# A change to a kernel

A Trainium2 kernel in raw Bass. Each change is traced through the code before it is run; then its result is given, and at the end why.

## The inputs

The reference program's inputs, by name, type and shape:

~~~text
x: float32 [8, 128, 128]
ctx_768: float32 [8, 128, 96]
mask_BxS_bf1: bool [8, 128]
mask_BxS2_bf1: bool [8, 128]
mask_BxS2_bk0: bool [8, 128]
L0_attn_Wq: float32 [128, 1024]
L0_attn_Wk: float32 [128, 1024]
L0_attn_Wv: float32 [128, 1024]
L0_attn_Wo: float32 [1024, 128]
L0_xattn_Wq: float32 [128, 512]
L0_xattn_Wk: float32 [96, 512]
L0_xattn_Wv: float32 [96, 512]
L0_xattn_Wout: float32 [512, 128]
L0_xattn_bout: float32 [128]
L0_ffn_router_w: float32 [8, 128]
L0_ffn_w1: float32 [8, 128, 512]
L0_ffn_b1: float32 [8, 512]
L0_ffn_w2: float32 [8, 512, 128]
L0_ffn_b2: float32 [8, 128]
L1_attn_Wq: float32 [16, 128, 64]
L1_attn_Wk: float32 [16, 128, 64]
L1_attn_Wv: float32 [16, 128, 64]
L1_attn_proj_w: float32 [128, 1024]
L1_attn_proj_b: float32 [128]
L1_xattn_Wq: float32 [128, 128]
L1_xattn_Wk: float32 [96, 128]
L1_xattn_Wv: float32 [96, 128]
L1_xattn_W_film_in: float32 [128, 256]
L1_xattn_b_film_in: float32 [256]
L1_xattn_W_film_out: float32 [128, 256]
L1_xattn_b_film_out: float32 [256]
L1_xattn_g_norm_in: float32 [128]
L1_xattn_b_norm_in: float32 [128]
L1_xattn_g_norm_out: float32 [128]
L1_xattn_b_norm_out: float32 [128]
L1_xattn_g_ffn: float32 [128]
L1_xattn_b_ffn: float32 [128]
L1_xattn_W1: float32 [128, 512]
L1_xattn_b1: float32 [512]
L1_xattn_W2: float32 [512, 128]
L1_xattn_b2: float32 [128]
L1_xattn_log_dt: float32 [128]
L1_xattn_A_re: float32 [128, 64]
L1_xattn_A_im: float32 [128, 64]
L1_xattn_C_re: float32 [128, 64]
L1_xattn_C_im: float32 [128, 64]
L1_xattn_D_skip: float32 [128]
L1_xattn_mod_gate: float32 []
L1_ffn_wqkv: float32 [2, 128, 1536]
L1_ffn_q_scale: float32 [2, 64]
L1_ffn_k_scale: float32 [2, 64]
L1_ffn_wo: float32 [2, 512, 128]
L1_ffn_ln_g: float32 [2, 128]
L1_ffn_ln_b: float32 [2, 128]
L1_ffn_w1: float32 [2, 128, 682]
L1_ffn_b1: float32 [2, 682]
L1_ffn_w2: float32 [2, 341, 128]
L1_ffn_b2: float32 [2, 128]
L2_attn_Wq: float32 [128, 128]
L2_attn_bq: float32 [128]
L2_attn_Wk: float32 [128, 128]
L2_attn_bk: float32 [128]
L2_attn_Wv: float32 [128, 128]
L2_attn_bv: float32 [128]
L2_attn_Wo: float32 [128, 128]
L2_attn_bo: float32 [128]
L2_attn_rel_k_emb: float32 [257, 8]
L2_attn_rel_v_emb: float32 [257, 8]
L2_xattn_Wq: float32 [128, 128]
L2_xattn_Wk: float32 [96, 128]
L2_xattn_Wv: float32 [96, 128]
L2_xattn_Wo: float32 [128, 128]
L2_ffn_gate_w: float32 [128, 8]
L2_ffn_w1: float32 [8, 128, 512]
L2_ffn_w2: float32 [8, 512, 128]
L3_attn_Wq_down: float32 [128, 1024]
L3_attn_Wk_down: float32 [128, 1024]
L3_attn_Wv_down: float32 [128, 1024]
L3_attn_Wq_up_c: float32 [64, 4]
L3_attn_Wq_up_e: float32 [64, 4]
L3_attn_Wk_up_c: float32 [64, 4]
L3_attn_Wk_up_e: float32 [64, 4]
L3_attn_Wv_up: float32 [64, 8]
L3_attn_Wc: float32 [128, 128]
L3_xattn_ln_x_g: float32 [96]
L3_xattn_ln_x_b: float32 [96]
L3_xattn_ln_l_g: float32 [128]
L3_xattn_ln_l_b: float32 [128]
L3_xattn_qn_g: float32 [64]
L3_xattn_kn_g: float32 [64]
L3_xattn_Wq: float32 [128, 128]
L3_xattn_Wkv: float32 [256, 96]
L3_xattn_Wlkv: float32 [256, 128]
L3_xattn_Wo: float32 [128, 128]
L3_xattn_bo: float32 [128]
L3_ffn_w_g: float32 [128, 8]
L3_ffn_c_fc: float32 [8, 128, 512]
L3_ffn_c_proj: float32 [8, 512, 128]
~~~

## The kernel

This version passes the check below. Parts that the changes do not touch are left out, as marked.

~~~python
import itertools
from contextlib import ExitStack
import numpy as np
import concourse.bass as bass
from concourse import mybir
LAYERS = (0, 1, 2, 3, 4, 5, 6, 7, 8, 9, 10, 11)
ALU = mybir.AluOpType
ACT = mybir.ActivationFunctionType
F32 = mybir.dt.float32
BF16 = mybir.dt.bfloat16
AX_X = mybir.AxisListType.X
ds = bass.ds
P = 128
# ... lines 14 to 47 left out
class Core:
# ... lines 49 to 67 left out
    def take_masks(self, dve):
        dve.wait_ge(self.inputs_loaded, 64)
        self.nc.vector.tensor_copy(self.text_on[:, :], self.text_bytes[:, :])
        self.nc.vector.tensor_scalar(self.key_bias[:, :], self.mask_bytes[:, 0:B * P], 1.0, FAR, ALU.subtract, ALU.mult)
# ... lines 72 to 77 stand in the diff
        m = Marks(self.ln_sem[engine], names, self.ln_passed[engine])
        self.ln_passed[engine] += len(m.names)
# ... lines 80 to 93 left out
def for_heads(bias, n=4):
    return bias.unsqueeze(1).broadcast_to([bias.shape[0], n, bias.shape[1]])
def layer_l0_xattn(core, tag, w):
    nc, ps, norm = core.nc, core.ps, NormInBlock(core)
    H, K = 8, 64
    CH = H * K // P
    S_BANKS, T_BANKS, F_BANKS, O_BANKS = (0, 1), (2, 3), (4, 5), (6, 7)
# ... lines 101 to 112 left out
        core.count(n) for n in (
            "ones_set", "x_out", "x_biased", "bank_filled", "bank_emptied", "attn_scores", "attn_tops", "attn_shifted",
            "attn_turned", "attn_exped", "attn_valued", "attn_inverse", "attn_normed", "attn_added"))
# ... lines 116 to 126 left out
    with nc.Block(tag, no_gpsimd_drain=True) as block:
        @block.gpsimd
        def _(pool):
# ... lines 130 to 133 left out
            for h in range(2):
                pool.wait_ge(norm.xn.sem, norm.batch(norm.xn, B // 2 * (h + 1) - 1))
                xs = core.x[:, B // 2 * h:B // 2 * (h + 1), :]
                nc.gpsimd.tensor_tensor(xs, xs, bo.unsqueeze(1).broadcast_to([P, B // 2, D]), ALU.add) \
# ... lines 138 to 140 left out
        def _(pe):
# ... lines 142 to 163 left out
            for fill in first:
                if fill == ("v", 0):
                    norm.pe(pe, 0, O_BANKS[0])
# ... lines 167 to 169 left out
            norm.pe(pe, 1, O_BANKS[1])
            for n in TURNS:
                if 0 <= n < B:
                    for par in range(2):
# ... lines 174 to 176 left out
                        for i in range(CH):
                            t = nc.tensor.transpose(ps[T_BANKS[par]][:, i * P:(i + 1) * P],
                                                    shift[:, par, i * P:(i + 1) * P], core.ident[:, :])
# ... lines 180 to 221 left out
        def _(act):
# ... lines 223 to 237 left out
            for fill in first:
                if fill == ("q", 0, 0):
                    act.wait_ge(norm.turned.sem, norm.half(norm.turned, 0))
                    nc.scalar.copy(core.xnT[:, half(0)], ps[O_BANKS[0]][:, :]).then_inc(x_out.sem, x_out.up())
# ... lines 242 to 253 left out
        def _(dve):
# ... lines 255 to 257 left out
            nc.vector.tensor_copy(core.xnT[:, half(1)], ps[O_BANKS[1]][:, :]).then_inc(x_out.sem, x_out.up())
# ... lines 259 to 296 left out
class NormInBlock:
    EVENTS = ("stats", "aggr", "eps", "rstd", "xn", "turned")
    def __init__(self, core, src=None, out=None, earlier=None):
        self.core, self.nc = core, core.nc
# ... lines 301 to 310 left out
        nc, core, half = self.nc, self.core, B // 2
# ... lines 312 to 321 left out
        core, half = self.core, B // 2
# ... lines 323 to 333 left out
        core, half = self.core, B // 2
# ... lines 335 to 338 left out
    def pe(self, pe, h, bank):
        for b in range(B // 2 * h, B // 2 * (h + 1)):
            pe.wait_ge(self.xn.sem, self.batch(self.xn, b))
            t = self.nc.tensor.transpose(self.core.ps[bank][:, b % 4 * P:(b % 4 + 1) * P], self.out[:, b, :],
                                         self.core.ident[:, :])
        t.then_inc(self.turned.sem, self.turned.up())
class SmallHeads:
# ... lines 346 to 348 left out
    def __init__(self, core, c, wo, more=None, o=None):
        self.core, self.nc, self.wo = core, core.nc, wo
# ... lines 351 to 382 left out
    def pe_masks(self, pe, p, bias):
        for n in (2 * p, 2 * p + 1):
            on, mask = bias(p // 2, n % 4)
            self.nc.tensor.matmul(self.by_head(self.core.ps[n % 4][:, :]), on, mask, start=True, stop=False)
    def pe_turn(self, pe, p):
        for n in (2 * p, 2 * p + 1):
# ... lines 389 to 391 left out
            for i in range(4):
                t = self.nc.tensor.transpose(self.core.ps[4 + n % 2][:, i * P:(i + 1) * P],
                                             self.shift[:, n % 4, i * P:(i + 1) * P], self.core.ident[:, :])
# ... lines 395 to 407 left out
    def pe_back(self, pe, b, bank):
        for j in range(4):
            t = self.nc.tensor.transpose(self.core.ps[bank][:, j * P:(j + 1) * P],
                                         self.oT[:, j * P:(j + 1) * P], self.core.ident[:, :])
        t.then_inc(self.back.sem, self.back.up())
    def pe_turn_out(self, pe, b, bank):
        self.nc.tensor.transpose(self.core.ps[bank][:, 0:P], self.o_of(b).rearrange("p h d -> p (h d)"),
                                 self.core.ident[:, :]).then_inc(self.turned_out.sem, self.turned_out.up())
    def pe_project(self, pe, b, bank):
# ... lines 417 to 424 stand in the diff
                pe.wait_ge(self.normed.sem, self.normed.at((p - 4) // 2))
                self.pe_turn_out(pe, (p - 4) // 2, 7)
            if p + 2 < self.STEPS:
                before_scores(p + 2)
                self.pe_free(pe, p + 2)
                self.pe_masks(pe, p + 2, bias)
                self.pe_products(pe, p + 2, False, True)
            if p % 2 and 0 <= (p - 3) // 2 < B:
                b = (p - 3) // 2
                pe.wait_ge(self.outs.sem, self.outs.at(b))
                if b > 0:
                    pe.wait_ge(self.added.sem, self.added.at(b - 1))
                self.pe_back(pe, b, 7)
            if 1 <= p <= self.STEPS:
                self.pe_values(pe, p - 1)
            if p % 2 == 0 and 0 <= (p - 4) // 2 < B:
                self.pe_project(pe, (p - 4) // 2, 7)
# ... lines 442 to 446 left out
    def dve_shift(self, dve, p):
        for n in (2 * p, 2 * p + 1):
            dve.wait_ge(self.tops.sem, self.tops.at(n))
            self.nc.vector.tensor_tensor(self.by_head(self.shift[:, n % 4, :]), self.by_head(self.core.ps[n % 4][:, :]),
                                         self.top[:, n % 4, :].unsqueeze(2).broadcast_to([P, 4, P]), ALU.add) \
                .then_inc(self.shifted.sem, self.shifted.up())
    def dve_norm(self, dve, b, bank):
# ... lines 454 to 457 left out
        self.nc.vector.tensor_tensor(self.o_of(b), o[:, :, 0:8],
                                     self.inv[:, b % 2, :].unsqueeze(2).broadcast_to([P, 16, 8]), ALU.mult) \
# ... lines 460 to 496 left out
def layer_l2_xattn(core, tag, w):
    nc, ps, norm = core.nc, core.ps, NormInBlock(core)
# ... lines 499 to 503 left out
        core.count(n) for n in ("ones_set", "keys_made", "values_made", "keys_out", "keys_read",
                                                "keys_out1", "values_out", "x_out", "queries_made", "queries_out"))
    half = lambda h: slice(h * BANK, h * BANK + BANK)
    made = lambda bank: ps[bank][:, :].rearrange("p (b h d) -> p b h d", b=4, h=16)
    with nc.Block(tag, no_gpsimd_drain=True) as block:
# ... lines 509 to 518 left out
        def _(pe):
# ... lines 520 to 534 left out
            def before_scores(p):
# ... lines 536 to 539 left out
                    pe.wait_ge(values_out.sem, values_out.at(1))
                if p == 8:
                    pe.wait_ge(keys_out1.sem, keys_out1.at(3))
# ... lines 543 to 549 stand in the diff
            act.wait_ge(*core.w_loaded[tag])
            act.wait_ge(keys_made.sem, keys_made.at(0))
            for i in range(4):
# ... lines 553 to 576 left out
def layer_l3_attn(core, tag, w):
    nc, ps, norm = core.nc, core.ps, NormInBlock(core)
# ... lines 579 to 586 left out
    (ones_set, eff_made, eff_out, x_out, made, rotated, k_summed, q_summed, keys_out, values_made, values_out) = (
        core.count(n) for n in ("ones_set", "eff_made", "eff_out", "x_out", "made", "rotated",
                                                "k_summed", "q_summed", "keys_out", "values_made", "values_out"))
    half = lambda h: slice(h * BANK, h * BANK + BANK)
    ORDER = (("k", eff_k[:, 0, :]), ("ks", eff_k[:, 1, :]), ("q", eff_q[:, 0, :]), ("qs", eff_q[:, 1, :]))
    with nc.Block(tag, no_gpsimd_drain=True) as block:
# ... lines 593 to 605 left out
        def _(pe):
# ... lines 607 to 633 left out
            def before_scores(p):
# ... lines 635 to 637 left out
                    pe.wait_ge(rotated.sem, rotated.at(3))
                if p in (0, 8):
# ... lines 640 to 646 stand in the diff
            act.wait_ge(*core.w_loaded[tag])
            for n, eff in enumerate((eff_q, eff_k)):
# ... lines 649 to 668 left out
        def _(dve):
# ... lines 670 to 673 left out
            def rotate(h):
                for n, (name, table) in enumerate((("k", cos), ("ks", sin), ("q", cos), ("qs", sin))):
                    dve.wait_ge(made.sem, made.at(4 * h + n))
                    nc.vector.tensor_tensor(rope[name][:, half(h)].rearrange("p (b t) -> p b t", t=P),
                                            ps[4 * h + n][:, :].rearrange("p (b t) -> p b t", t=P),
                                            table.unsqueeze(1).broadcast_to([P, 4, P]), ALU.mult) \
# ... lines 680 to 696 left out
        self.core, self.nc, self.tag = core, core.nc, tag
# ... lines 698 to 700 left out
        self.picks, self.before = [c.take(B, 8) for _ in range(2)], [c.take(B, 8) for _ in range(2)]
# ... lines 702 to 708 left out
    def pe(self, pe):
        for b in range(B):
            mm = self.nc.tensor.matmul(self.scores()[:, b * 8:(b + 1) * 8], self.core.xnT[:, b * P:(b + 1) * P], self.wr,
                                       start=True, stop=True)
        mm.then_inc(self.scored.sem, self.scored.up())
# ... lines 714 to 825 left out
def mixture(core, tag, c, w1, w2, act_func, route, aside=None):
    nc, ps, x, norm = core.nc, core.ps, core.x, NormInBlock(core)
# ... lines 828 to 830 left out
    UP_BANKS, Y_BANKS = (0, 1, 2, 3), (4, 5, 6)
# ... lines 832 to 837 left out
    with nc.Block(tag, no_gpsimd_drain=True) as block:
# ... lines 839 to 855 left out
        def _(pe):
            def up(u):
# ... lines 858 to 860 left out
                for i in range(HC):
                    if u > 0:
                        pe.wait_ge(up_out.sem, up_out.at((u - 1) * HC + i))
                    nc.tensor.matmul(ps[UP_BANKS[i]][:, :], wa[e % 2][:, i * P:(i + 1) * P], core.xnT[:, half(h)],
                                     start=True, stop=True).then_inc(up_made.sem, up_made.up())
            def down(u):
# ... lines 867 to 870 left out
                for t in range(4):
                    for i in range(HC):
# ... lines 873 to 878 stand in the diff
            pe.wait_ge(x_out.sem, x_out.at(1))
            route.pe(pe)
            for u in range(UNITS + 1):
                if u < UNITS:
                    up(u)
                if u == COUNTS_AT:
# ... lines 885 to 890 stand in the diff
            act.wait_ge(norm.turned.sem, norm.half(norm.turned, 0))
            nc.scalar.copy(core.xnT[:, half(0)], ps[Y_BANKS[0]][:, :]).then_inc(x_out.sem, x_out.up())
            route.act(act)
            core.load_table(act_func)
            for u in range(UNITS):
                if u >= 2:
                    act.wait_ge(down_made.sem, down_made.at(u - 2))
                for i in range(HC):
                    act.wait_ge(up_made.sem, up_made.at(u * HC + i))
                    nc.scalar.activation(hT[u % 2][:, i, :], ps[UP_BANKS[i]][:, :], act_func) \
# ... lines 901 to 927 left out
def over_experts(col):
    return col.unsqueeze(2).broadcast_to([P, B, 8])
# ... lines 930 to 955 left out
def layer_l3_ffn(core, tag, w, w1, w2):
    nc, ps, x, norm = core.nc, core.ps, core.x, NormInBlock(core)
# ... lines 958 to 965 left out
    UP_BANKS, Y_BANKS = (0, 1, 2, 3), (4, 5, 6)
# ... lines 967 to 970 left out
    made, back = [c.take(3, D) for _ in range(FIRST, LAST)], c.take(2 * B, D)
# ... lines 972 to 982 left out
    with nc.Block(tag, no_gpsimd_drain=True) as block:
# ... lines 984 to 1030 left out
        def _(pe):
            def up(j):
# ... lines 1033 to 1035 left out
                for i in range(HC):
                    if j > 0:
                        pe.wait_ge(up_out.sem, up_out.at((j - 1) * HC + i))
                    nc.tensor.matmul(ps[UP_BANKS[i]][:, 0:N(j)], wa[:, e, i * P:(i + 1) * P], tokens,
# ... lines 1040 to 1051 left out
            def turn(g):
# ... lines 1053 to 1057 left out
                else:
                    pe.wait_ge(emptied.sem, emptied.at(0))
# ... lines 1060 to 1065 stand in the diff
            pe.wait_ge(x_out.sem, x_out.at(1))
            route.pe(pe)
            for j in range(A):
# ... lines 1069 to 1086 left out
        def _(act):
# ... lines 1088 to 1097 left out
            for j in range(len(jobs)):
# ... lines 1099 to 1105 left out
                for i in range(HC):
                    act.wait_ge(up_made.sem, up_made.at(j * HC + i))
                    nc.scalar.activation(hT[j % 2][:, i, 0:N(j)], ps[UP_BANKS[i]][:, 0:N(j)], ACT.Gelu) \
# ... lines 1109 to 1166 left out
def layer_l0_ffn(core, tag, w, w1, w2):
    nc, ps, norm = core.nc, core.ps, NormInBlock(core)
# ... lines 1169 to 1182 left out
    UP_BANKS, DOWN_BANKS, TURN_BANK, OUT_BANKS = (0, 1, 2), (3, 4), 5, (6, 7)
# ... lines 1184 to 1187 left out
        core.count(n) for n in (
            "route_chain", "route_logits", "route_shifted", "route_exp", "route_by_token", "route_by_expert",
            "route_chosen", "route_gates", "route_picks", "route_counts", "x_out", "rows_loaded", "attn_tops",
            "attn_shifted", "attn_scores", "qk_out", "attn_projected", "attn_exped", "attn_valued", "attn_outs",
            "bank_filled", "bank_emptied", "attn_turned", "attn_added"))
# ... lines 1193 to 1196 left out
    with nc.Block(tag, no_gpsimd_drain=True) as block:
# ... lines 1198 to 1206 left out
        def _(pool):
            for h in range(2):
                norm.pool(pool, h)
            pool.wait_ge(weighed.sem, weighed.at(3))
# ... lines 1211 to 1223 stand in the diff
            nc.tensor.matmul(ps[3][:, 0:64], tri, flat(mask), start=True, stop=True).then_inc(counted.sem, counted.up())
            for b in range(B):
# ... lines 1226 to 1229 left out
                nc.tensor.matmul(ps[UP_BANKS[b % 3]][:, 0:E * CAP], core.xn[:, b, :],
# ... lines 1231 to 1235 left out
            def turn(task):
# ... lines 1237 to 1245 left out
                for i in range(4):
                    src = (scored if kind == "given" else yT)[:, 4 * h + i, first:last, :].rearrange("p e c -> p (e c)")
                    t = nc.tensor.transpose(ps[TURN_BANK][0:CAP * (last - first), i * P:(i + 1) * P], src,
                                            core.ident[:, :])
                t.then_inc(filled.sem, filled.up())
            for e in range(E + 3):
                if e < E:
                    for i in range(HC):
# ... lines 1254 to 1256 left out
                        nc.tensor.matmul(ps[UP_BANKS[m % 3]][:, 0:N], wa[:, e, i * P:(i + 1) * P],
# ... lines 1258 to 1281 left out
        def _(act):
# ... lines 1283 to 1288 left out
            for b in range(B):
                act.wait_ge(gathered.sem, gathered.at(b))
                nc.scalar.copy(taken[:, :, b, :], ps[UP_BANKS[b % 3]][:, 0:E * CAP].rearrange("p (e c) -> p e c", e=E)) \
                    .then_inc(copied.sem, copied.up())
            for e in range(E):
                if e >= 2:
                    act.wait_ge(down.sem, down.at(e - 2))
                for i in range(HC):
                    m = HC * e + i
                    act.wait_ge(up.sem, up.at(m))
                    nc.scalar.activation(hT[e % 2][:, i, :], ps[UP_BANKS[m % 3]][:, 0:N], ACT.Gelu,
                                         bias=b1[:, e, i:i + 1]).then_inc(gelu.sem, gelu.up())
        @block.vector
        def _(dve):
# ... lines 1303 to 1323 left out
            spread_out = lambda a, n: flat(a)[:, by_two(n)].unsqueeze(2).broadcast_to([P, 2 * E, CAP])
# ... lines 1325 to 1356 left out
def layer_l0_attn(core, tag, w):
    nc, ps, norm = core.nc, core.ps, NormInBlock(core)
# ... lines 1359 to 1361 left out
    both = c.take(2 * CH, D)
    ek, ekT, us, gg, mm = c.take(CH, P), c.take(CH * P), c.take(CH * P), c.take(CH, D), c.take(D)
    top, tot, inv = c.take(2, CH), c.take(2, CH), c.take(2, CH)
    K_BANKS, T_BANKS, U_BANKS, G_BANKS = (0, 1), (2, 3), (4, 5), (6, 7)
# ... lines 1366 to 1370 left out
        core.count(n) for n in (
            "x_out", "keys_out1", "keys_out", "keys_made", "attn_tops", "attn_exped", "attn_turned", "qk_out",
            "exped_left", "queries_made", "queries_out", "attn_shifted", "attn_scores", "attn_inverse", "attn_normed",
            "attn_valued", "attn_outs", "attn_projected", "attn_added"))
    with nc.Block(tag, no_gpsimd_drain=True) as block:
# ... lines 1376 to 1451 left out
        def _(act):
            def exps(b):
                for n in range(2):
                    act.wait_ge(tops.sem, tops.at(2 * b + n))
                    for i in range(4):
                        j = 4 * n + i
                        e = nc.scalar.activation(ek[:, j, :], ps[K_BANKS[n]][:, i * P:(i + 1) * P], ACT.Exp,
                                                 bias=top[:, b % 2, j:j + 1], accum_out=tot[:, b % 2, j:j + 1])
# ... lines 1460 to 1481 left out
        def _(dve):
# ... lines 1483 to 1493 left out
            for s in range(B + 2):
# ... lines 1495 to 1506 left out
                if 0 <= s - 1 < B:
                    dve.wait_ge(inverse.sem, inverse.at(s - 1))
                    for n in range(2):
                        dve.wait_ge(heads_made.sem, heads_made.at(2 * (s - 1) + n))
                        nc.vector.tensor_tensor(gg[:, chunks(n), :], by_chunk(ps[G_BANKS[n]][:, :]),
                                                inv[:, (s - 1) % 2, chunks(n)].unsqueeze(2).broadcast_to([P, 4, P]),
# ... lines 1513 to 1519 left out
def layer_l1_attn(core, tag, w):
    nc, ps, norm = core.nc, core.ps, NormInBlock(core)
    H, K, UNITS, STEPS = 16, 64, B // 2, 2 * B
    S_BANKS, T_BANKS, F_BANKS, O_BANKS = (0, 1), (2, 3), (4, 5), (6, 7)
# ... lines 1524 to 1539 left out
        core.count(n) for n in (
            "ones_set", "x_out", "bank_filled", "bank_emptied", "v_stored", "v_loaded0", "v_loaded1",
            "attn_scores", "attn_tops", "attn_shifted", "attn_turned", "attn_exped", "attn_valued", "attn_inverse",
            "attn_normed", "attn_added"))
# ... lines 1544 to 1556 left out
    with nc.Block(tag, no_gpsimd_drain=True) as block:
# ... lines 1558 to 1583 left out
        def _(pe):
# ... lines 1585 to 1590 left out
            def project(u, m):
# ... lines 1592 to 1596 left out
                else:
                    weight, first = (wq, 4 * (m - 4)) if m < 8 else (wk, 4 * (m - 8))
                    for i in range(4):
                        for n in range(2):
                            t = nc.tensor.matmul(
                                tokens(out[rows(n), i * P:(i + 1) * P]), weight[:, (first + i) * K:(first + i + 1) * K],
# ... lines 1603 to 1608 stand in the diff
                if 0 <= n < STEPS:
                    for i in range(2):
# ... lines 1611 to 1613 left out
                        for j in range(4):
                            t = nc.tensor.transpose(ps[T_BANKS[i]][:, j * P:(j + 1) * P],
                                                    shift[:, i, j * P:(j + 1) * P], core.ident[:, :])
# ... lines 1617 to 1643 left out
                if n == -5:
                    norm.pe(pe, 1, O_BANKS[1])
                if 0 <= n < STEPS:
# ... lines 1647 to 1651 left out
                    for i in range(2):
# ... lines 1653 to 1655 left out
                        for j in range(4):
                            t = nc.tensor.matmul(ps[O_BANKS[i]][:, j * (K + 1):(j + 1) * (K + 1)], prob[:, 4 * i + j, :],
                                                 vaug[:, b % 4, 8 * i + n % 2 * 4 + j, :], start=True, stop=True)
                        t.then_inc(valued.sem, valued.up())
                if 0 <= n - 1 < STEPS:
                    pe.wait_ge(normed.sem, normed.at(2 * (n - 1) + 1))
                    out = bank()
                    for j in range(4):
                        t = nc.tensor.transpose(out[:, j * P:(j + 1) * P], o[:, (n - 1) % 2, j, :], core.ident[:, :])
                    t.then_inc(filled.sem, filled.up())
                if finished(n) is not None:
                    pe.wait_ge(emptied.sem, emptied.at(place["yT", finished(n), 1]))
                    out = bank()
                    for i in range(2):
                        t = nc.tensor.transpose(out[:, i * P:(i + 1) * P], yT[:, i, :], core.ident[:, :])
                    t.then_inc(filled.sem, filled.up())
        @block.scalar
        def _(act):
# ... lines 1674 to 1694 left out
            nc.scalar.copy(core.xnT[:, half(0)], ps[O_BANKS[0]][:, :]).then_inc(x_out.sem, x_out.up())
            for n in TURNS:
# ... lines 1697 to 1701 left out
                if finished(n) is not None:
                    for i in range(2):
                        nc.scalar.activation(yT[:, :, rows(i)], tokens(bank()[:, 0:P]), ACT.Identity, bias=bp) \
# ... lines 1705 to 1718 left out
        def _(dve):
# ... lines 1720 to 1722 left out
            nc.vector.tensor_copy(core.xnT[:, half(1)], ps[O_BANKS[1]][:, :]).then_inc(x_out.sem, x_out.up())
# ... lines 1724 to 1749 left out
        super().__init__(core, out=out)
        self.first, self.chained = core.count("norm_first"), core.count("chained")
    def pool(self, pool, h):
        core, tt, rows = self.core, self.nc.gpsimd.tensor_tensor, slice(B // 2 * h, B // 2 * (h + 1))
# ... lines 1754 to 1763 left out
def layer_l3_xattn(core, tag, w):
    nc, ps = core.nc, core.ps
# ... lines 1766 to 1791 left out
        core.count(n) for n in (
            "ones_set", "qk_turned", "keys_out1", "keys_made", "values_made", "values_out", "squared", "reduced",
            "summed", "rooted", "united", "turned_half", "keys_out", "x_out", "x_biased", "qk_made", "made_squared",
            "made_reduced", "made_clamped", "made_rooted", "added_half", "keys_read", "queries_out", "queries_made",
            "qk_out", "attn_scores", "attn_tops", "attn_shifted", "attn_turned", "attn_exped", "attn_valued",
            "attn_inverse", "attn_normed", "attn_turned_out", "attn_outT", "attn_projected", "attn_added"))
    TURNS = range(-2, STEPS + 1)
    with nc.Block(tag, no_gpsimd_drain=True) as block:
        @block.gpsimd
        def _(pool):
# ... lines 1802 to 1809 left out
            for s in range(STEPS):
                pool.wait_ge(made_clamped.sem, made_clamped.at(s))
                nc.gpsimd.tensor_tensor(rn2, ss2, power[:, 0:8], ALU.pow).then_inc(made_rooted.sem, made_rooted.up())
                if s < 2:
                    pool.wait_ge(norm.xn.sem, norm.batch(norm.xn, B - 1))
                    xs = core.x[:, in_half(s), :]
                    nc.gpsimd.tensor_tensor(xs, xs, bo.unsqueeze(1).broadcast_to([P, B // 2, D]), ALU.add) \
                        .then_inc(biased.sem, biased.up())
        @block.tensor
        def _(pe):
            for n in range(2):
                for b in range(B // 2 * n, B // 2 * (n + 1)):
                    t = nc.tensor.transpose(ps[n][0:CTX, b % 4 * P:(b % 4 + 1) * P], core.ctxk[:, b, :], core.ident[:, :])
# ... lines 1823 to 1844 left out
            def make_values(s):
                if s > 0:
                    pe.wait_ge(queries_out.sem, queries_out.at(2 * (s - 1) + 1))
                for b in range(2 * s, 2 * s + 2):
                    t = nc.tensor.matmul(ps[5][:, b % 2 * P:(b % 2 + 1) * P], latT[:, b * P:(b + 1) * P], wvl,
# ... lines 1850 to 1855 stand in the diff
                    if s > 0:
                        pe.wait_ge(shifted.sem, shifted.at(2 * (s - 1) + 1))
# ... lines 1858 to 1866 left out
                if 0 <= s + 1 < STEPS:
                    pe.wait_ge(made_normed.sem, made_normed.at(s + 1))
                    pe.wait_ge(lat_values_out.sem, lat_values_out.at(s + 1))
                    for i in range(4):
                        t = nc.tensor.transpose(ps[5][:, i * P:(i + 1) * P], qk[:, i, :], core.ident[:, :])
# ... lines 1872 to 1874 left out
                if s == -1:
                    pe.wait_ge(keys_normed.sem, keys_normed.at(1))
                    for n in range(2):
                        for b in range(B // 2 * n, B // 2 * (n + 1)):
                            t = nc.tensor.transpose(ps[n][:, b % 4 * P:(b % 4 + 1) * P], normed_keys[:, b, :], core.ident[:, :])
                        t.then_inc(keys_turned.sem, keys_turned.up())
                if 0 <= s - 1 < STEPS:
# ... lines 1882 to 1884 left out
                    for i in range(2):
                        t = nc.tensor.transpose(ps[7][:, i * P:(i + 1) * P], o[:, i, :], core.ident[:, :])
                    t.then_inc(turned_out.sem, turned_out.up())
                if 0 <= s < STEPS:
                    for h in range(H):
# ... lines 1890 to 1894 left out
                        for i in range(4):
                            t = nc.tensor.transpose(ps[2 + h][:, i * P:(i + 1) * P], shift[:, h, i * P:(i + 1) * P],
                                                    core.ident[:, :])
# ... lines 1898 to 1918 left out
        def _(act):
            core.load_table(ACT.Exp)
            act.wait_ge(*core.w_loaded[tag])
            for n in range(2):
                act.wait_ge(context_turned.sem, context_turned.at(n))
                nc.scalar.activation(cnT[0:CTX, half(n)], ps[n][0:CTX, :], ACT.Identity, bias=bx[0:CTX], scale=gx[0:CTX]) \
# ... lines 1925 to 1934 left out
            for h in range(2):
                act.wait_ge(norm.turned.sem, norm.half(norm.turned, h))
                nc.scalar.activation(latT[:, half(h)], ps[6 + h][:, :], ACT.Identity, bias=bl, scale=gl) \
# ... lines 1938 to 1973 left out
        def _(dve):
# ... lines 1975 to 1984 left out
            def spread(rn):
                return rn.unsqueeze(2).broadcast_to([P, 8, K])
            for s in TURNS:
                if 0 <= s - 1 < STEPS:
# ... lines 1989 to 1992 left out
                    nc.vector.tensor_tensor(by_head(flat(o)), out[:, :, 0:K], inv.unsqueeze(2).broadcast_to([P, 4, K]),
# ... lines 1994 to 2000 left out
                if 0 <= s < STEPS:
# ... lines 2002 to 2005 left out
                    for h in range(H):
                        dve.wait_ge(tops.sem, tops.at(2 * s + h))
                        nc.vector.tensor_tensor(by_key(shift[:, h, :]), by_key(ps[h][:, :]),
                                                top[:, h, :].unsqueeze(2).broadcast_to([P, 2, 2 * P]), ALU.add) \
# ... lines 2010 to 2033 left out
def layer_l2_attn(core, tag, w):
    nc, ps, norm = core.nc, core.ps, NormInBlock(core)
# ... lines 2036 to 2060 left out
        core.count(n) for n in ("ones_set", "x_out", "queries_made", "keys_made", "values_made", "masked_out",
                                "queries_out", "keys_read", "keys_out", "values_out", "rel_made", "rel_out_act",
                                "rel_out_dve", "x_biased", "relv_made", "relv_act", "relv_dve", "relv_back",
                                "relv_inverse", "relv_normed", "relv_summed"))
    half = lambda h: slice(h * BANK, h * BANK + BANK)
    with nc.Block(tag, no_gpsimd_drain=True) as block:
        @block.gpsimd
        def _(pool):
# ... lines 2069 to 2080 left out
            nc.gpsimd.tensor_tensor(core.x[:, :, :], core.x[:, :, :], bo.unsqueeze(1).broadcast_to([P, B, D]),
# ... lines 2082 to 2084 left out
                nc.gpsimd.tensor_tensor(sm.o_of(b), sm.o_of(b), part[:, b % 2, :, :], ALU.add) \
                    .then_inc(relv_summed.sem, relv_summed.up())
# ... lines 2087 to 2092 stand in the diff
                pe.wait_ge(x_out.sem, x_out.at(h))
                nc.tensor.matmul(ps[4 + h][:, :], wq, core.xnT[:, half(h)], start=True, stop=True) \
# ... lines 2095 to 2121 left out
            def relative(p):
                for n in (2 * p, 2 * p + 1):
                    for i in range(4):
                        s = nc.tensor.matmul(ps[n % 4][:, i * P:(i + 1) * P], sm.prob_of(n)[:, i, :],
                                             core.ident[:, :], start=False, stop=(i == 3))
# ... lines 2127 to 2159 left out
            for step in range(B + 2):
                if step < B:
# ... lines 2162 to 2164 left out
                    for j in range(4):
                        t = nc.tensor.transpose(ps[step][:, j * P:(j + 1) * P], oR[:, step, j, :], core.ident[:, :])
# ... lines 2167 to 2173 left out
        def _(act):
# ... lines 2175 to 2179 left out
            for i in range(4):
                nc.scalar.activation(qm[:, i, half(0)], ps[4][:, :], ACT.Identity, scale=of_four[:, i:i + 1],
                                     bias=bq[:, i:i + 1]).then_inc(masked_out.sem, masked_out.up())
            nc.scalar.activation(sm.qT[:, half(0)], ps[4][:, :], ACT.Identity, bias=bq1) \
                .then_inc(queries_out.sem, queries_out.up())
            for h in range(2):
                act.wait_ge(keys_made.sem, keys_made.at(h))
                nc.scalar.activation(keys[:, half(h)], ps[6 + h][:, :], ACT.Identity, bias=bk[:, 0:1]) \
# ... lines 2188 to 2273 left out
def layer_l1_ffn(core, tag, w):
    nc, ps = core.nc, core.ps
# ... lines 2276 to 2278 left out
    A_BANKS, T_BANKS, QK_BANKS, O_BANKS = (0, 1), (2, 3), (4, 5), (6, 7)
# ... lines 2280 to 2282 left out
    X_BANK = ((6, 7), (4, 6))
    c = Carve(core.scratch)
    res, xn2, xn2T, moved = c.take(B, D), c.take(2, D), c.take(B * P), c.take(2, HF)
    sq, unit_, turned, cosed, rotated = (c.take(2, BANK) for _ in range(5))
# ... lines 2287 to 2310 left out
        core.count(n) for n in (
            "ones_set", "x_biased", "x_turned", "keys_out1", "x_out", "qk_made", "squared", "values_made", "values_out",
            "reduced", "summed", "rooted", "united", "turned_half", "added_half", "qk_turned", "qk_out", "attn_scores",
            "attn_tops", "attn_shifted", "attn_turned", "attn_exped", "attn_valued", "attn_inverse", "attn_normed",
            "attn_turned_out", "attn_outT", "attn_projected", "attn_added", "made_turned", "keys_out", "shift_dve",
            "made_reduced", "made_clamped", "made_rooted", "made_normed", "gated_up", "gated_gelu", "gated_gate",
# ... lines 2317 to 2319 left out
    with nc.Block(tag, no_gpsimd_drain=True) as block:
# ... lines 2321 to 2376 left out
        def _(pe):
            def turn_x(d, h):
# ... lines 2379 to 2382 left out
                else:
                    pe.wait_ge(joined.sem, joined.at(2 * (d - 1) + h))
                    pe.wait_ge(taken.sem, taken.at(hand_at(d, -1)))
                    for b in range(B // 2 * h, B // 2 * (h + 1)):
                        t = nc.tensor.transpose(ps[bank][:, b % 4 * P:(b % 4 + 1) * P], res[:, b, :], core.ident[:, :])
# ... lines 2388 to 2403 left out
            def turn_qk(g):
                for n in range(2):
# ... lines 2406 to 2408 left out
                    for i in range(4):
                        t = nc.tensor.transpose(ps[T_BANKS[n]][:, i * P:(i + 1) * P], rotated[:, n, i * P:(i + 1) * P],
                                                core.ident[:, :])
# ... lines 2412 to 2430 left out
            def turn_out(g):
                pe.wait_ge(normed.sem, normed.at(2 * g + 1))
                for i in range(4):
                    t = nc.tensor.transpose(ps[O_BANKS[0]][:, i * P:(i + 1) * P],
                                            o.rearrange("p h k -> p (h k)")[:, i * P:(i + 1) * P], core.ident[:, :])
                t.then_inc(turned_out.sem, turned_out.up())
            def turn_shifted(g):
                for n in range(2):
                    pe.wait_ge(shifted.sem, shifted.at(2 * g + n))
                    for i in range(4):
                        t = nc.tensor.transpose(ps[T_BANKS[n]][:, i * P:(i + 1) * P], shift[:, n, i * P:(i + 1) * P],
                                                core.ident[:, :])
                    t.then_inc(turned_s.sem, turned_s.up())
            def project_out(d, g):
# ... lines 2445 to 2447 left out
                for i in range(4):
                    m = nc.tensor.matmul(ps[O_BANKS[1]][:, Y_AT:Y_AT + D], oT[:, i, :], wo[d][:, i, :],
                                         start=(i == 0), stop=(i == 3))
                m.then_inc(projected.sem, projected.up())
            def hand(d, n, bank):
# ... lines 2453 to 2455 left out
                if n > 0:
                    pe.wait_ge(xn_made.sem, xn_made.at(2 * (g - 1) + 1))
                    t = nc.tensor.transpose(ps[bank][:, HF:HF + P], xn2[:, (g - 1) % 2, :], core.ident[:, :])
# ... lines 2459 to 2462 left out
            def value(g):
# ... lines 2464 to 2467 left out
                for n in range(2):
                    pe.wait_ge(exped.sem, exped.at(2 * g + n))
                    for i in range(4):
                        m = nc.tensor.matmul(ps[O_BANKS[n]][:, i * (K + 1):(i + 1) * (K + 1)], prob[:, n, i, :],
# ... lines 2472 to 2483 left out
            def down(d, h):
                pe.wait_ge(gated.sem, gated.at(chunk_at(d, h, CHUNKS - 1)))
                for t in range(4):
                    for i, m in enumerate(WIDTHS):
# ... lines 2488 to 2493 stand in the diff
            for d in range(DEPTH):
                if d == 0:
# ... lines 2496 to 2545 left out
        def _(act):
            def low(d, h):
                turned_x = norm.half(norm.turned, h) if d == 0 else x_turned.at(2 * (d - 1) + h)
                act.wait_ge(norm.turned.sem if d == 0 else x_turned.sem, turned_x)
                nc.scalar.copy(core.xnT[0:HF, half(h)], ps[X_BANK[d][h]][0:HF, :]).then_inc(x_low.sem, x_low.up())
# ... lines 2551 to 2559 left out
            def copy_out(g):
                act.wait_ge(turned_out.sem, turned_out.at(g))
                nc.scalar.copy(oT.rearrange("p i t -> p (i t)"), ps[O_BANKS[0]][:, :]).then_inc(outT.sem, outT.up())
            def take(d, n, bank):
                act.wait_ge(handed.sem, handed.at(hand_at(d, n)))
                if n > 0:
                    a = nc.scalar.activation(xn2T[:, (n - 1) * P:n * P], ps[bank][:, HF:HF + P], ACT.Identity,
                                             bias=lb[d], scale=lg[d])
# ... lines 2568 to 2570 left out
            def scale(g):
# ... lines 2572 to 2576 left out
                for part, src in ((0, res[:, g % 8, 0:HF]), (HF, moved[:, g % 2, :])):
                    nc.scalar.activation(xn2[:, g % 2, part:part + HF], src, ACT.Identity, bias=offset, scale=rstd) \
                        .then_inc(xn_made.sem, xn_made.up())
            def gelu(d, h, i):
# ... lines 2581 to 2584 left out
                nc.scalar.activation(gl[0:m, n % 2, :], ps[GATED_BANKS[h][i][1]][0:m, :], ACT.Gelu, bias=bg[d][0:m, i:i + 1]) \
# ... lines 2586 to 2643 left out
        def _(dve):
            def high(d, h):
# ... lines 2646 to 2648 left out
                nc.vector.tensor_copy(by_token(core.xnT[HF:P, half(h)])[:, :, 1:P],
                                      by_token(ps[X_BANK[d][h]][HF:P, :])[:, :, 0:P - 1]).then_inc(x_high.sem, x_high.up())
# ... lines 2651 to 2805 left out
    N, R, S = SSM, TAPS, SEGMENTS
# ... lines 2807 to 2870 left out
def top_attention(core, tag, c, spare, toe, wq, wk, wv, film, film_bias, gate, g_in, b_in, u, scale_out, shift_out):
    nc, ps, norm = core.nc, core.ps, NormInBlock(core)
# ... lines 2873 to 2895 left out
    with nc.Block(tag, no_gpsimd_drain=True) as block:
# ... lines 2897 to 3005 left out
        def _(act):
# ... lines 3007 to 3023 left out
            for t in TURNS:
                if 0 <= t - 1 < B:
# ... lines 3026 to 3029 left out
                    for h in range(H):
                        a = nc.scalar.activation(e_left[:, h, :], left[:, b % 2 * H + h, :], ACT.Exp,
                                                 bias=nmax[:, b % 2, h:h + 1], accum_out=tot_left[:, b % 2, h:h + 1])
                    a.then_inc(exped_left.sem, exped_left.up())
                if 0 <= t < B:
# ... lines 3035 to 3037 left out
                    for h in range(H):
                        a = nc.scalar.activation(e[:, h, :], s[:, t % 2 * H + h, :], ACT.Exp,
                                                 bias=nmax[:, t % 2, h:h + 1], accum_out=tot[:, t % 2, h:h + 1])
                    a.then_inc(exped.sem, exped.up())
                if 0 <= t - 2 < B:
# ... lines 3043 to 3047 left out
                    for n, out in enumerate((film_in[:, 0, :], scale_out[:, b, :])):
                        nc.scalar.activation(out, bank[:, n * P:(n + 1) * P], ACT.Identity, scale=gate,
                                             bias=core.ones[:, 0:1]).then_inc(film_out.sem, film_out.up())
# ... lines 3051 to 3328 left out
def build(nc, x_in, ctx_in, ctxk_in, masks_in, text_in, ssm_in, out, weights, experts):
    names = [LAYER_NAMES[n] for n in LAYERS]
    with ExitStack() as ctx:
# ... lines 3332 to 3377 left out
        with nc.Block("start", no_gpsimd_drain=True) as block:
            @block.sync
            def _(sp):
# ... lines 3381 to 3391 left out
                sp.dma_start(core.taken_dram[0:n * P, :].rearrange("(t p) d -> p t d", p=P),
                             core.zeros[:, :].unsqueeze(1).broadcast_to([P, n, D])).then_inc(core.taken_cleared, 16)
# ... lines 3394 to 3400 left out
            def _(pool):
# ... lines 3402 to 3419 left out
                nc.gpsimd.memset(core.ident[:, :], 0.0).then_inc(prepared, 1)
# ... lines 3421 to 3470 left out
~~~

## The check

Each version is built for the chip and then run in the instruction-level simulator with its race detector on. The run must end, and the outputs must be finite and agree with the reference within bounds. A version can fail by a data race, a semaphore race, a deadlock, NaN or inf, wrong values, a read of memory that it has not written, or a refusal by the build. The simulator fills memory that was never written with NaN and refuses most reads of bytes that still belong to an earlier tile.

## Change 1, to the kernel above

~~~diff
--- before.py
+++ after.py
@@ -72,6 +72,11 @@
         self.nc.vector.tensor_scalar(self.lat_key_bias[:, :, 0:P],
                                      self.mask_bytes[:, B * P:].rearrange("p (b k) -> p b k", b=B), 1.0, FAR,
                                      ALU.subtract, ALU.mult)
+    def keep_clock(self, bank, n):
+        out = self.ps[bank][:, :].rearrange("p (n k) -> p n k", k=P)
+        for _ in range(n):
+            self.nc.tensor.matmul(out, self.ident[:, :], self.ident[:, :].unsqueeze(1).broadcast_to([P, 4, P]),
+                                  start=True, stop=True)
     def load_table(self, func):
         self.nc.scalar.activation(self.unused[:, :], self.ones[:, 0:1], func)
     def ln_marks(self, engine, names):
@@ -417,8 +422,10 @@
         pe.wait_ge(self.outT.sem, self.outT.at(b))
         self.nc.tensor.matmul(self.core.ps[bank][:, P:P + D], self.o2[:, b % 2, :], self.wo, start=True, stop=True) \
             .then_inc(self.projected.sem, self.projected.up())
-    def pe(self, pe, bias, before_scores):
+    def pe(self, pe, bias, before_scores, first_wait):
         for p in range(-2, self.STEPS + 3):
+            if p == 0:
+                self.core.keep_clock(6, first_wait)
             if 0 <= p < self.STEPS:
                 self.pe_turn(pe, p)
             if p % 2 == 0 and 0 <= (p - 4) // 2 < B:
@@ -543,7 +550,7 @@
                     pe.wait_ge(queries_out.sem, queries_out.at(1))
             sm.pe(pe, lambda b, j: (core.ones_bf[32 * j:32 * j + 1, :],
                                     core.key_bias[32 * j:32 * j + 1, b * P:(b + 1) * P].unsqueeze(1)
-                                    .broadcast_to([1, 4, P])), before_scores)
+                                    .broadcast_to([1, 4, P])), before_scores, 1)
         @block.scalar
         def _(act):
             core.load_table(ACT.Exp)
@@ -640,7 +647,7 @@
                     pe.wait_ge(q_summed.sem, q_summed.at(p // 8))
                     pe.wait_ge(keys_out.sem, keys_out.at(p // 2 + 3))
             sm.pe(pe, lambda b, j: (core.ident_bf[:, :], core.causal_bf[:, :].unsqueeze(1).broadcast_to([P, 4, P])),
-                  before_scores)
+                  before_scores, 2)
         @block.scalar
         def _(act):
             core.load_table(ACT.Exp)
@@ -873,6 +880,7 @@
                         mm = nc.tensor.matmul(ps[Y_BANKS[u % 3]][:, t * P:(t + 1) * P], hT[h][:, i, t * P:(t + 1) * P],
                                               wb[e % 2][:, i, :], start=(i == 0), stop=(i == HC - 1))
                 mm.then_inc(down_made.sem, down_made.up())
+            core.keep_clock(UP_BANKS[0], 3)
             for h in range(2):
                 norm.pe(pe, h, Y_BANKS[h])
             pe.wait_ge(*core.w_loaded[tag])
@@ -885,6 +893,7 @@
                     route.pe_counts(pe)
                 if u > 0:
                     down(u - 1)
+            core.keep_clock(UP_BANKS[0], 1)
         @block.scalar
         def _(act):
             core.load_table(ACT.Exp)
@@ -1060,6 +1069,7 @@
                 for t in range(groups[g].start, groups[g].stop):
                     m = nc.tensor.transpose(ps[TURN_BANKS[g]][:, t % 4 * P:(t % 4 + 1) * P], taken[:, t, :], core.ident[:, :])
                 m.then_inc(filled.sem, filled.up())
+            core.keep_clock(UP_BANKS[0], 2)
             for h in range(2):
                 norm.pe(pe, h, Y_BANKS[h])
             pe.wait_ge(*core.w_loaded[tag])
@@ -1211,13 +1221,16 @@
             conv_kernels(core, pool, 2)
         @block.tensor
         def _(pe):
+            core.keep_clock(0, 3)
             for h in range(2):
                 norm.pe(pe, h, OUT_BANKS[h])
             for h in range(2):
                 pe.wait_ge(x_out.sem, x_out.at(h))
             pe_logits(core, pe, tag, wr, logits_done)
+            core.keep_clock(2, 1)
             pe.wait_ge(ready.sem, ready.at(0))
             nc.tensor.transpose(ps[1][0:64, 0:P], flat(prob), core.ident[:, :]).then_inc(turned.sem, turned.up())
+            core.keep_clock(2, 2)
             pe.wait_ge(chosen.sem, chosen.at(0))
             nc.tensor.transpose(ps[2][:, 0:64], left, core.ident[0:64, 0:64]).then_inc(back.sem, back.up())
             pe.wait_ge(masked.sem, masked.at(0))
@@ -1603,6 +1616,7 @@
                                 tokens(core.xnT[:, 2 * u * P:2 * u * P + 2 * P])[:, :, rows(n)], start=True, stop=True)
                 t.then_inc(filled.sem, filled.up())
             pe.wait_ge(*core.w_loaded[tag])
+            core.keep_clock(O_BANKS[0], 2)
             norm.pe(pe, 0, O_BANKS[0])
             pe.wait_ge(x_out.sem, x_out.at(0))
             for n in TURNS:
@@ -1850,6 +1864,8 @@
                                          start=True, stop=True)
                 t.then_inc(lat_values.sem, lat_values.up())
             for s in TURNS:
+                if s == 0:
+                    core.keep_clock(7, 3)
                 if 0 <= s < STEPS:
                     pe.wait_ge(queries_out.sem, queries_out.at(2 * s + 1))
                     pe.wait_ge(keys_out.sem, keys_out.at(1))
@@ -2087,6 +2103,7 @@
         @block.tensor
         def _(pe):
             pe.wait_ge(*core.w_loaded[tag])
+            core.keep_clock(2, 3)
             for h in range(2):
                 norm.pe(pe, h, h)
             for h in range(2):
@@ -2488,6 +2505,7 @@
                         mm = nc.tensor.matmul(ps[DOWN_BANK[h]][:, t * P:(t + 1) * P], hT[h][0:m, i, t * P:(t + 1) * P],
                                               w2[d][0:m, i, :], start=(i == 0), stop=(i == CHUNKS - 1))
                 mm.then_inc(down_made.sem, down_made.up())
+            core.keep_clock(X_BANK[0][0], 2)
             for h in range(2):
                 turn_x(0, h)
             pe.wait_ge(*core.w_loaded[tag])
~~~

### Trace

1. The diff, hunk by hunk.
- `Core.keep_clock(bank, n)`: n fp32 matmuls of `ident` by `ident` broadcast four times, filling `ps[bank]`. It contains no wait and no increment.
- `SmallHeads.pe`: new argument `first_wait`. At `p == 0`, `keep_clock(6, first_wait)` runs before `pe_turn(pe, 0)`.
- Call in `layer_l2_xattn`: `first_wait` 1. Call in `layer_l3_attn`: `first_wait` 2.
- `mixture`: bank 0, three at the start and one after the unit loop.
- `layer_l3_ffn`: bank 0, two at the start.
- `layer_l0_ffn`: bank 0, three at the start; bank 2, one after `pe_logits` and two after the `turned` transpose.
- `layer_l1_attn`: bank 6, two before `norm.pe(pe, 0, O_BANKS[0])`.
- `layer_l3_xattn`: bank 7, three at `s == 0`.
- `layer_l2_attn`: bank 2, three at the start.
- `layer_l1_ffn`: bank 6, two before `turn_x(0, 0)`.

2. Is the instruction legal? The output is viewed as [128, 4, 128], 512 fp32 columns, which is 2048 bytes or one bank. The Trainium skill's PSUM page allows one bank per matmul. The stationary operand is 128 by 128. The moving operand reads [128, 4, 128] with a zero step in the middle dimension, the shape already used by `core.causal_bf[:, :].unsqueeze(1).broadcast_to([P, 4, P])`. Both operands are the same tensor, so their dtypes agree. Legal.

3. Who writes `ident`? The pool's `nc.gpsimd.memset(core.ident[:, :], 0.0)` is in block "start", and the rest of that preparation is left out. Layers use `core.ident` in transposes without a visible wait for `prepared`; `layer_l3_xattn`'s `pe` opens at once with a transpose through `core.ident` into `ps[n]`. That body shows no wait, so the block boundary must already order the start block's preparation of `ident` and the previous block's PSUM readers before the tensor queue. This closes both the read of `ident` and the reuse of any bank at the head of a block.

4. Calls at block heads. `mixture`, `layer_l3_ffn`, `layer_l2_attn`, `layer_l1_ffn` and the first call in `layer_l0_ffn` come ahead of every visible PSUM reader of their block. Later writes to the same banks come from the tensor engine, whose matmuls start and complete in program order. In `layer_l1_attn` the call is followed by `norm.pe` into the same bank 6, and the ACT copy waits for `norm.turned`. These close by step 3.

5. `mixture`, last call, bank 0. The last reader is the activation of `up_made.at((UNITS-1)*HC)` from `ps[UP_BANKS[0]]`. `down(UNITS-1)` precedes the call and multiplies `hT[h][:, i, ...]`, which that activation writes. Its wait is in the left-out lines 867 to 870, but without one the matmul would read unwritten `hT`. The data dependence puts the bank 0 read before the new matmul. Closed.

6. `layer_l0_ffn`, bank 2. Later stages print `ps[1]` for `turned`, `ps[2]` for `back` and `ps[3]` for `counted`. The bank of the logits is left out. The first printed use of bank 2 is the `back` transpose, after both calls and on the same engine. Its reader waits for `back`. No conflict is visible.

7. `layer_l3_xattn`, bank 7 at `s == 0`. The earlier reader is ACT: `nc.scalar.activation(latT[:, half(h)], ps[6 + h][:, :], ...)`, with bank 7 at h = 1. Does the tensor engine wait for it by then? At s = -1 it waits for `made_normed.at(0)` and `lat_values_out.at(0)`. If either chain passes through ACT after `latT`, the read is ordered. The producers are left out, so this stays open but plausible; the first printed turn use of bank 7 is `turned_out` at s = 1.

8. `SmallHeads.pe`, trips. At p = -2 the body runs `before_scores(0)`, `pe_free(0)`, masks and products in banks 0 and 1. At p = -1 it does the same for 1, in banks 2 and 3. At p = 0 the new call writes bank 6, then `pe_turn(0)` writes banks 4 and 5, and `pe_values(0)` comes only at p = 1. No open mask accumulation lies in bank 6, so no `start=True` clears another group's bits.

9. Who held bank 6 in `layer_l3_attn`? `rotate(h)` reads `ps[4 * h + n][:, :]` on the vector engine. With h = 1 and n = 2, that is bank 6, after `dve.wait_ge(made.sem, made.at(6))`; its `rotated` value is `rotated.at(6)`. Does the tensor queue wait for that before p = 0? The printed waits reachable through `before_scores(0)` and `(1)` are `rotated.at(3)`, `q_summed.at(0)` and `keys_out.at(3)`. `rotated.at(3)` covers only h = 0, banks 0 to 3. `q_summed.at(p // 8)` is value 0 at p = 0 and value 1 only at p = 8, so half 1 of the queries is deferred to p = 8. `keys_out.at(p // 2 + 3)` is 3 at p = 0 and 7 at p = 8, again half 0 first. None of these values names the second half.

10. Why could the earlier code reuse banks 4 to 7? `pe_turn(0)` consumes `shift`, which DVE writes in `dve_shift`. If both rotations stand ahead of that on the vector queue, waiting for `shifted` places the PSUM reads of h = 1 before banks 4 and 5 are overwritten, and before `pe_values(0)` at p = 1. The new call stands in front of `pe_turn(0)`, so it loses that ordering. It cannot borrow it from masks or products either, since those need only half 0.

11. Can another wait save it? A wait for `rotated.at(6)` or later in lines 607 to 633, or a half-0 `keys_out` or `values_out` produced by DVE after `rotate(1)`, would order the read. Those lines are left out. Against an earlier full wait stands the printed `rotated.at(3)`: had the queue already waited for a later `rotated` value, this one would have no use. On the printed lines, DVE's read of bank 6 and the two matmuls are unordered. The PSUM page says two engines on one bank and quadrant at once raise a collision, and that TensorE does not stall for it.

12. `layer_l2_xattn` has the same shape: `keys_out1.at(3)` is waited for only at p = 8, so a second-half evacuation may also still be running at p = 0. Its bank is left out, so nothing is settled there.

13. Weighing. The new instruction is legal, its operands are initialised, and the head-of-block calls close by the block boundary. The first-ranked fault is bank 6 in `layer_l3_attn`: `rotate(1)` reads `ps[6]` on DVE while the dummy matmuls write it, with no printed wait between them. It depends on the left-out waits and on which engine fills `keys_out` and `values_out`; bank 7 in `layer_l3_xattn` is second. The new waits add no cycle, and the dummy results are never consumed, so hang and wrong values are less likely. The race detector is expected to report a PSUM data race.

Verdict before the run: it fails with a data race (chance of passing: 40 in 100).

### Result

The version failed with a data race.

~~~text
PsumBankConflict: PSUM bank conflict (core 0): DVE READ(bank6) and the earlier PE WRITE(bank6) both use PSUM bank 6, partitions 0-31, and nothing orders them: the earlier instruction is PE instruction #4819 and engine DVE is only synchronized with PE instructions through #4813.
Prior Instruction I-12290 :  PE Matmult out=[dt.float32@bank6_set:[[512, 128], [1, 512]]] in=[dt.float32@ident_set:[[128, 128], [0, 4], [1, 128]], dt.float32@ident_set:[[128, 128], [1, 128]]] start_tensor_calc=True stop_tensor_calc=True tile_size=(128, 128) tile_position=(0, 0) 
Current Instruction I-12997 : DVE TensorTensor wait:S[made]>=7 out=[dt.float32@scratch_set+14640:[[25088, 128], [1, 512]]] in=[dt.float32@bank6_set:[[512, 128], [1, 512]], dt.float32@weights1_set+3280:[[7680, 128], [0, 4], [1, 128]]] op=AluOpType.mult  update:S[rotated]++1
~~~

## Trying a fix

Step 9 found this. The PE write is `keep_clock(6, first_wait)` at `p == 0` in `layer_l3_attn`; the DVE read waiting for `made` >= 7 is `rotate(1)`, n = 2. The queue must wait for `rotated.at(6)` after scores 0 and 1 are issued, just before the dummy matmuls.

~~~diff
--- before.py
+++ after.py
@@ -423,7 +423,9 @@
         self.nc.tensor.matmul(self.core.ps[bank][:, P:P + D], self.o2[:, b % 2, :], self.wo, start=True, stop=True) \
             .then_inc(self.projected.sem, self.projected.up())
-    def pe(self, pe, bias, before_scores, first_wait):
+    def pe(self, pe, bias, before_scores, first_wait, bank_read=None):
         for p in range(-2, self.STEPS + 3):
             if p == 0:
+                if bank_read is not None:
+                    pe.wait_ge(*bank_read)
                 self.core.keep_clock(6, first_wait)
             if 0 <= p < self.STEPS:
@@ -648,5 +650,5 @@
                     pe.wait_ge(keys_out.sem, keys_out.at(p // 2 + 3))
             sm.pe(pe, lambda b, j: (core.ident_bf[:, :], core.causal_bf[:, :].unsqueeze(1).broadcast_to([P, 4, P])),
-                  before_scores, 2)
+                  before_scores, 2, (rotated.sem, rotated.at(6)))
         @block.scalar
         def _(act):
~~~

`rotated.at(6)` is raised by the reported read itself. No deadlock is expected: the `made` matmuls precede this point, and the transpose into bank 4 that follows already depended on `rotate(1)` starting. The semaphore gains no increment. The main risk is a second fault hidden by this one: bank 7 in `layer_l3_xattn`, whose guarding waits rest on left-out lines. Chance of passing: 77 in 100.

The patched version passed the check.

The pass confirms that, in the simulator, waiting for `rotated.at(6)` orders the dummy matmuls behind the reported read without a deadlock; the patched version was not run on a chip. The patch cures the fault and keeps both dummies, but they can no longer start before that read ends. "The queue must wait" is too strong: dropping this call would also do. The forecast's bank 4 argument guessed at left-out waits.

## Why change 1 failed

The deciding rule is the message's: two engines on one bank and partitions need an order, and the Trainium skill's PSUM page agrees for bank and quadrant. A wait of the reader on the projection does not order a later PE write behind the read.

Before the change no such write preceded `pe_turn(pe, 0)`; its wait for `shifted`, in left-out lines, likely protected the bank.

A chip could be harmed (not run): overlap raises a collision, and a dummy landing first replaces the query product with identity values.

The trace in hindsight. Steps 9 and 10 decided it: the right layer, bank, reader and lost order.

Step 9, "value 0 at p = 0 and value 1 only at p = 8", is false as wait values: those are indices. The message turns `made.at(6)` into 7, so the thresholds are likely 1 and 2; likewise "3" and "7" for `keys_out` are indices, not wait values.

Step 13, "The new waits add no cycle", is false: the change adds no waits. Its "the dummy results are never consumed" is false too: in the simulated order I-12997 read bank 6 after the dummy had written it.

Steps 10 and 11 rested on left-out waits; the message settles that none orders this pair. Steps 5 and 7 also leaned on unseen lines. Step 5's "would read unwritten `hT`" is wrong: `hT[u % 2]` is reused from u = 2, so with more than two units (`UNITS` is set in left-out lines) a missing wait there would be a race that could give an earlier unit's stale values. The doubts of steps 7 and 12 raised nothing in the passing run: the patched version leaves the dummies of `layer_l3_xattn` and `layer_l2_xattn` as the change put them. That settles only the simulator's view.

To carry over. When a matmul or other PSUM write is put in front of an existing instruction, check that every earlier use of its bank and partitions by another engine is already ordered before that point, directly or through other waits, since a wait belonging to the following instruction does not cover it.
